# A change to a kernel

A Trainium2 kernel in raw Bass. Each change is traced through the code before it is run; then its result is given, and at the end why.

## The inputs

From the reference program:

~~~python
kernel_name = 'mk_cond_seq_d1_seqx_r4_234aa5'
~~~

The reference program's inputs, by name, type and shape:

~~~text
x: float32 [32, 64, 256]
cond_2048: float32 [32, 512]
mask_BxS_ik0: int32 [32, 64]
L0_cond_norm_scale: float32 [256]
L0_cond_norm_bias: float32 [256]
L0_cond_Wq: float32 [256, 256]
L0_cond_bq: float32 [256]
L0_cond_Wk: float32 [256, 256]
L0_cond_bk: float32 [256]
L0_cond_Wv: float32 [256, 256]
L0_cond_bv: float32 [256]
L0_cond_film_emb_W: float32 [512, 512]
L0_cond_film_emb_b: float32 [512]
L0_cond_film_norm_scale: float32 [256]
L0_cond_film_norm_bias: float32 [256]
L0_cond_film_out_W: float32 [256, 256]
L0_cond_film_out_b: float32 [256]
~~~

## The kernel

This version passes the check below. Parts that the changes do not touch are left out, as marked.

~~~python
from contextlib import ExitStack
import concourse.bass as bass
from concourse import mybir
F32 = mybir.dt.float32
F32R = mybir.dt.float32r
I32 = mybir.dt.int32
ALU = mybir.AluOpType
ACT = mybir.ActivationFunctionType
X = mybir.AxisListType.X
P = 128
EPS = 1e-5
MASKED = -1e30
MASKED_EXP = -3e38
class Unit:
    def __init__(self, pair, side):
        self.pair, self.side = pair, side
    def back(self, n):
        return Unit(self.pair + (self.side - n) // 2, (self.side - n) % 2)
    def times(self, n, plus=0):
        return self.pair * (2 * n) + (self.side * n + plus)
    def within(self, units):
        return not isinstance(self.pair, int) or 0 <= self.times(1) < units
def wait(engine, semaphore, value):
    if not isinstance(value, int) or value > 0:
        engine.wait_ge(semaphore, value)
def build(nc, x, cond, mask, norm_scale, norm_bias, wq, bq, wk, bk, wv, bv, film_w, film_b,
          film_scale, film_bias, out_w, out_b, consts, out):
    B, T, D = x.shape
    E = cond.shape[1]
    HEAD = 16
    H = D // HEAD
    KD = D // P
    KE = E // P
    TILES = 2
    UT = TILES * P
    UNITS = B * T // UT
    UB = UT // T
    TB = P // T
    PAIR = 2 * HEAD
    G = P // PAIR
    V0, K0, O0 = D, 2 * D, 3 * D
    ROWS = PAIR + 1
    STEPS = UNITS + 3
    LOOP = (4, UNITS - 2)
# ... lines 45 to 47 left out
    with ExitStack() as ctx:
        def sb(name, shape, dt=F32):
            return ctx.enter_context(nc.sbuf_tensor(name, shape, dt))
        def sem(name):
            return ctx.enter_context(nc.semaphore(name))
        def bank(name):
            return ctx.enter_context(nc.psum_tensor(name, [P, 512], F32))
        const = sb("const", [P, P + PAIR + P // HEAD])
        ident = const[:, 0:P]
        head_mask = const[:, P:P + PAIR]
        head_ones = const[:, P + PAIR:P + PAIR + P // HEAD]
        w_raw = sb("w_raw", [P, KD, 4 * D])
        w_hi = sb("w_hi", [P, KD, 4 * D], F32R)
        w_lo = sb("w_lo", [P, KD, 4 * D], F32R)
        w_full = sb("w_full", [P, KD, 4 * D])
        VECS = 6 * KD
# ... lines 64 to 71 left out
        b_rows = sb("b_rows", [ROWS, 4 * D], F32R)
        one_rows = sb("one_rows", [ROWS, P], F32R)
# ... lines 74 to 86 left out
        def two(name, shape, dt=F32):
            return [sb(f"{name}{i}", shape, dt) for i in range(2)]
        xa = two("xa", [P, TILES, D])
        xr = two("xr", [P, TILES, D])
# ... lines 91 to 99 left out
        k_max = two("k_max", [P, KD * UB])
        k_sum = two("k_sum", [P, KD * UB])
        k_rec = two("k_rec", [P, KD * UB])
        k_exp = two("k_exp", [P, KD, UT])
        k_soft = two("k_soft", [P, KD, UT])
        q_max = two("q_max", [P, TILES, H])
        q_sub = two("q_sub", [P, TILES, D])
        q_exp = two("q_exp", [P, TILES, D])
        v = two("v", [P, TILES, D])
        qk_t = two("qk_t", [P, TILES, 2, KD, P])
        a_diag = two("a_diag", [P, TB, TILES, KD, P])
        q_rec = two("q_rec", [P, TILES, H])
        y = two("y", [P, TILES, D])
        bn2 = two("bn2", [P, TILES, 6])
# ... lines 114 to 118 left out
        yn = two("yn", [P, TILES, D])
        hp = two("hp", [P, KD, UT])
        th = two("th", [P, KD, UT])
        h2 = two("h2", [P, KD, UT])
        h_hi = two("h_hi", [P, KD, UT], F32R)
        h_lo = two("h_lo", [P, KD, UT], F32R)
        res = two("res", [P, TILES, D])
        ps_z, ps_k, ps_qv0, ps_qv1, ps_t0, ps_t1, ps_a, ps_y = [bank(f"ps{i}") for i in range(8)]
        ps_qv = [ps_qv0, ps_qv1]
        ps_t = [ps_t0, ps_t1]
        ps_h = ps_t
        ps_o = ps_y
        A_COLS = TILES * KD * PAIR
        a_bank = [ps_a, ps_y]
        den_ps = ps_a[:, 256:256 + TILES * H].rearrange("p (j h) -> p j h", j=TILES)
        s_vec, s_vecps = sem("s_vec"), sem("s_vecps")
        s_const, s_cols, s_wk, s_w, s_brow, s_wo, s_mask, s_cond, s_film = map(
            sem, ["s_const", "s_cols", "s_wk", "s_w", "s_brow", "s_wo", "s_mask", "s_cond", "s_film"])
# ... lines 137 to 139 left out
        s_ctanh, s_csilu, s_ctps, s_ct, s_fps, s_f1, s_filmdone = map(
            sem, ["s_ctanh", "s_csilu", "s_ctps", "s_ct", "s_fps", "s_f1", "s_filmdone"])
# ... lines 142 to 144 left out
        bn_done, aggr_done, stats_x, rstd_x, shift_x, z_done = map(
            sem, ["bn_done", "aggr_done", "stats_x", "rstd_x", "shift_x", "z_done"])
        zt_full, zhi_done, zlo_done = map(sem, ["zt_full", "zhi_done", "zlo_done"])
        kt_full, kmax_done, kexp_done, krec_done, ksoft_done = map(
            sem, ["kt_full", "kmax_done", "kexp_done", "krec_done", "ksoft_done"])
        qv_full, qmax_done, qsub_done, qexp_done, v_done = map(
            sem, ["qv_full", "qmax_done", "qsub_done", "qexp_done", "v_done"])
        t_full, t_read = map(sem, ["t_full", "t_read"])
        a_full, a_read = map(sem, ["a_full", "a_read"])
        y_full, qrec_done, y_read = map(sem, ["y_full", "qrec_done", "y_read"])
        bn2_done, aggr2_done, stats_y, rstd_y, shift_y, yn_done = map(
            sem, ["bn2_done", "aggr2_done", "stats_y", "rstd_y", "shift_y", "yn_done"])
        h_full, film_act, film_dve, tanh_done, silu_done, hhi_done, hlo_done = map(
            sem, ["h_full", "film_act", "film_dve", "tanh_done", "silu_done", "hhi_done", "hlo_done"])
        o_full, res_done = map(sem, ["o_full", "res_done"])
        block = ctx.enter_context(nc.Block())
        def steps(engine, step):
            for s in range(LOOP[0]):
                step(Unit(s // 2, s % 2))
            with engine.Fori(LOOP[0] // 2, LOOP[1] // 2) as pair:
                step(Unit(pair, 0))
                step(Unit(pair, 1))
            for s in range(LOOP[1], STEPS):
                step(Unit(s // 2, s % 2))
        @block.sync
        def _(sp):
            def load_x(u):
                if u.within(UNITS):
                    wait(sp, z_done, u.times(TILES, -TILES))
                    sp.dma_start(xa[u.side][:], x_u[:, u.times(1)]).then_inc(x_in[u.side], 16)
            load_x(Unit(0, 0))
            for i, (vec, n) in enumerate(((norm_scale, KD), (norm_bias, KD), (film_scale, KD), (film_bias, KD),
                                          (film_b, 2 * KD))):
                sp.dma_start(vec_rows[i * KD:i * KD + n, :], vec.rearrange("(k p) -> k p", p=P)).then_inc(s_vec, 16)
            sp.dma_start(w_raw[:, :, K0:K0 + D], wk.rearrange("(k p) n -> p k n", p=P)).then_inc(s_wk, 16)
            sp.dma_start(mask_raw[64:65, :], mask.rearrange("(a b) t -> a (b t)", a=1)).then_inc(s_mask, 16)
            sp.dma_start(w_raw[:, :, 0:D], wq.rearrange("(k p) n -> p k n", p=P)).then_inc(s_w, 16)
            sp.dma_start(w_raw[:, :, V0:V0 + D], wv.rearrange("(k p) n -> p k n", p=P)).then_inc(s_w, 16)
            load_x(Unit(0, 1))
            for i, w in enumerate((bq, bv, bk, out_b)):
                sp.dma_start(b_raw[:, i * D:(i + 1) * D],
                             w.rearrange("(a n) -> a n", a=1).to_broadcast([ROWS, D])
                             ).then_inc(s_brow, 16)
            sp.dma_start(cond_s[:], cond).then_inc(s_cond, 16)
            sp.dma_start(film_raw[:], film_w.rearrange("(k p) n -> p k n", p=P)).then_inc(s_film, 16)
            sp.dma_start(w_raw[:, :, O0:O0 + D], out_w.rearrange("(k p) n -> p k n", p=P)).then_inc(s_wo, 16)
            def step(s):
                load_x(s.back(-2))
                u = s.back(2)
                if u.within(UNITS):
                    wait(sp, res_done, u.times(1, -1))
                    sp.dma_start(xr[u.side][:], x_u[:, u.times(1)]).then_inc(r_in[u.side], 16)
                u = s.back(3)
                if u.within(UNITS):
                    wait(sp, res_done, u.times(1, 1))
                    sp.dma_start(out_u[:, u.times(1)], res[u.side][:]).then_inc(stored[u.side], 16)
            steps(sp, step)
            for side in range(2):
                sp.wait_ge(stored[side], 16 * UNITS // 2)
        @block.gpsimd
        def _(pool):
            nc.gpsimd.memset(power[:], -0.5).then_inc(s_power, 1)
            nc.gpsimd.memset(tok_rows[:].bitcast(F32), 0.0).then_inc(s_zeros, 1)
            nc.gpsimd.memset(kt_rows[:].bitcast(F32), 0.0).then_inc(s_zeros, 1)
            nc.gpsimd.memset(one_rows[:].bitcast(F32), 0.0).then_inc(s_zeros, 1)
            pool.wait_ge(s_zeros, 3)
            for row in (0, 32):
                nc.gpsimd.memset(tok_rows[row:row + 1, :].bitcast(F32), 1.0).then_inc(s_zeros, 1)
                nc.gpsimd.memset(one_rows[row:row + 1, :].bitcast(F32), 1.0).then_inc(s_zeros, 1)
            nc.gpsimd.memset(kt_rows[64:65, :].bitcast(F32), 1.0).then_inc(s_zeros, 1)
            def normalise(u, stats, var, negative, scale, scale_done, offset, offset_done, used, src, dst, done):
                wait(pool, stats, u.times(1, 1))
                nc.gpsimd.tensor_tensor(scale[u.side][:], var[u.side][:], power[:], ALU.pow).then_inc(scale_done, 1)
                wait(pool, scale_done, u.times(1, 1))
                nc.gpsimd.tensor_tensor(offset[u.side][:], negative[u.side][:], scale[u.side][:],
                                        ALU.mult).then_inc(offset_done, 1)
                wait(pool, offset_done, u.times(1, 1))
                wait(pool, used, u.times(1, -1))
                for j in range(TILES):
                    nc.gpsimd.tensor_scalar(dst[u.side][:, j], src[u.side][:, j], scale[u.side][:, j:j + 1],
                                            offset[u.side][:, j:j + 1], ALU.mult, ALU.add).then_inc(done, 1)
            def z_of(u):
                normalise(u, stats_x, var_e, neg_mu, rstd, rstd_x, shift, shift_x, zt_full, xa, z, z_done)
            pool.wait_ge(s_power, 1)
            pool.wait_ge(s_zeros, 8)
            z_of(Unit(0, 0))
            z_of(Unit(0, 1))
            def step(s):
                u = s
                if u.within(UNITS):
                    wait(pool, krec_done, u.times(1, 1))
                    wait(pool, t_full, u.times(TILES, -TILES))
                    nc.gpsimd.tensor_tensor(
                        k_soft[u.side][:].rearrange("p k (b t) -> p (k b) t", t=T),
                        k_exp[u.side][:].rearrange("p k (b t) -> p (k b) t", t=T),
                        k_rec[u.side][:, :, None].to_broadcast([P, KD * UB, T]), ALU.mult).then_inc(ksoft_done, 1)
                u = s.back(2)
                if u.within(UNITS):
                    wait(pool, hhi_done, u.times(1, 1))
                    wait(pool, o_full, u.times(1, -1))
                    nc.gpsimd.tensor_tensor(h_lo[u.side][:], h2[u.side][:], h_hi[u.side][:].bitcast(F32),
                                            ALU.subtract).then_inc(hlo_done, 1)
                u = s.back(-2)
                if u.within(UNITS):
                    z_of(u)
                u = s.back(1)
                if u.within(UNITS):
                    normalise(u, stats_y, var_e2, neg_mu2, rstd2, rstd_y, shift2, shift_y, h_full, y, yn, yn_done)
            steps(pool, step)
        @block.scalar
        def _(act):
            act.dma_start(const[:], consts).then_inc(s_const, 16)
            def z_high(u):
                wait(act, zt_full, u.times(1, 1))
                wait(act, qv_full, u.times(TILES, -TILES))
                nc.scalar.activation(z_hi[u.side][:], ps_z[:].rearrange("p (k t) -> p k t", k=KD),
                                     ACT.Copy).then_inc(zhi_done, 1)
            z_high(Unit(0, 0))
            act.wait_ge(s_cond, 16)
            nc.scalar.activation(cond_t[:], cond_s[:], ACT.Tanh, scale=0.5).then_inc(s_ctanh, 1)
            def step(s):
                u = s.back(1)
                if u.within(UNITS):
                    wait(act, y_full, u.times(1, -1))
                    for j in range(TILES):
                        wait(act, t_full, u.times(TILES, j + 1))
                        nc.scalar.activation(qk_t[u.side][:, j].rearrange("p a k t -> p (a k t)"), ps_t[j][:],
                                             ACT.Copy).then_inc(t_read, 1)
                u = s
                if u.within(UNITS):
                    wait(act, kmax_done, u.times(1, 1))
                    wait(act, ksoft_done, u.times(1, -1))
                    for k in range(KD):
                        for b in range(UB):
                            n = k * UB + b
                            last = nc.scalar.activation(
                                k_exp[u.side][:, k, b * T:(b + 1) * T], ps_k[:, n * T:(n + 1) * T], ACT.Exp,
                                bias=k_max[u.side][:, n:n + 1], accum_out=k_sum[u.side][:, n:n + 1])
                    last.then_inc(kexp_done, 1)
                def v_of(u, j):
                    wait(act, qsub_done, u.times(TILES, j + 1))
                    wait(act, a_full, u.times(1, -1))
                    nc.scalar.activation(v[u.side][:, j], ps_qv[j][:, V0:V0 + D], ACT.Copy).then_inc(v_done, 1)
                if u.within(UNITS):
                    v_of(u, 0)
                u = s.back(2)
                if u.within(UNITS):
                    wait(act, h_full, u.times(1, 1))
                    wait(act, silu_done, u.times(1, -1))
                    for b in range(UB):
                        at = u.times(UB, b)
                        last = nc.scalar.activation(
                            hp[u.side][:, 0, b * T:(b + 1) * T], ps_h[0][:, b * T:(b + 1) * T], ACT.Identity,
                            bias=film_s[:, 0, bass.ds(at, 1)], scale=film_g[:, 0, bass.ds(at, 1)])
                    last.then_inc(film_act, 1)
                    wait(act, film_act, u.times(1, 1))
                    wait(act, film_dve, u.times(1, 1))
                    nc.scalar.activation(th[u.side][:], hp[u.side][:], ACT.Tanh, scale=0.5).then_inc(tanh_done, 1)
                    wait(act, silu_done, u.times(1, 1))
                    wait(act, o_full, u.times(1, -1))
                    nc.scalar.activation(h_hi[u.side][:], h2[u.side][:], ACT.Copy).then_inc(hhi_done, 1)
                u = s
                if u.within(UNITS):
                    v_of(u, 1)
                    wait(act, qsub_done, u.times(TILES, TILES))
                    wait(act, t_full, u.times(TILES, -TILES))
                    nc.scalar.activation(q_exp[u.side][:], q_sub[u.side][:], ACT.Exp).then_inc(qexp_done, 1)
                u = s.back(-1)
                if u.within(UNITS):
                    z_high(u)
            steps(act, step)
        @block.vector
        def _(dve):
            def stats(u, src, ready, ready_at, used, bn_t, bn_sem, mv_t, aggr_sem, var, negative, done):
                wait(dve, ready, ready_at)
                wait(dve, used, u.times(1, -1))
                for j in range(TILES):
                    last = nc.vector.bn_stats(bn_t[u.side][:, j], src[u.side][:, j])
                last.then_inc(bn_sem, 1)
                wait(dve, bn_sem, u.times(1, 1))
                for j in range(TILES):
                    last = nc.vector.bn_aggr(mv_t[u.side][:, j], bn_t[u.side][:, j])
                last.then_inc(aggr_sem, 1)
                wait(dve, aggr_sem, u.times(1, 1))
                nc.vector.tensor_scalar(var[u.side][:], mv_t[u.side][:, :, 1], EPS, None, ALU.add)
                nc.vector.tensor_scalar(negative[u.side][:], mv_t[u.side][:, :, 0], -1.0, None,
                                        ALU.mult).then_inc(done, 1)
            def x_stats(u):
                stats(u, xa, x_in[u.side], (u.pair + 1) * 16, shift_x, bn, bn_done, mv, aggr_done, var_e,
                      neg_mu, stats_x)
            def z_low(u):
                wait(dve, zhi_done, u.times(1, 1))
                nc.vector.tensor_tensor(z_lo[u.side][:], ps_z[:].rearrange("p (k t) -> p k t", k=KD),
                                        z_hi[u.side][:].bitcast(F32), ALU.subtract).then_inc(zlo_done, 1)
# ... lines 339 to 384 left out
            nc.vector.scalar_tensor_tensor(cond_silu[:], cond_t[:], 1.0, cond_s[:], ALU.add,
                                           ALU.mult).then_inc(s_csilu, 1)
            dve.wait_ge(s_wo, 16)
            nc.vector.tensor_scalar(w_full[:, :, O0:O0 + D], w_raw[:, :, O0:O0 + D], 0.5, None,
                                    ALU.mult).then_inc(s_full, 1)
            split(O0, 7)
            nc.vector.tensor_scalar(emb_b1[:], emb_b, 1.0, None, ALU.add).then_inc(s_f1, 1)
            dve.wait_ge(s_ctps, 1)
            nc.vector.tensor_copy(condT[:], ps_t1[:, 0:KE * B].rearrange("p (k b) -> p k b", k=KE)).then_inc(s_ct, 1)
            for side in range(2):
                last = nc.vector.memset(a_diag[side][:], 0.0)
            last.then_inc(s_f1, 1)
            dve.wait_ge(s_f1, 2)
            dve.wait_ge(s_fps, 1)
            for k in range(KD):
                nc.vector.tensor_scalar(film_1[:, k], ps_t0[:, k * B:(k + 1) * B], 0.5, emb_b1[:, k:k + 1],
                                        ALU.mult, ALU.add)
                last = nc.vector.tensor_scalar(film_2[:, k], ps_t0[:, (KD + k) * B:(KD + k + 1) * B], 0.5,
                                               emb_b[:, KD + k:KD + k + 1], ALU.mult, ALU.add)
            last.then_inc(s_f1, 1)
            dve.wait_ge(s_f1, 3)
            for k in range(KD):
                nc.vector.tensor_scalar(film_g[:, k], film_1[:, k], f_scale[:, k:k + 1], None, ALU.mult)
                last = nc.vector.scalar_tensor_tensor(film_s[:, k], film_1[:, k], f_bias[:, k:k + 1],
                                                      film_2[:, k], ALU.mult, ALU.add)
            last.then_inc(s_filmdone, 1)
            def q_of(u, j):
                wait(dve, qv_full, u.times(TILES, j + 1))
                wait(dve, qexp_done, u.times(1, -1))
                q = ps_qv[j][:, 0:D].rearrange("p (h c) -> p h c", c=HEAD)
                nc.vector.tensor_reduce(q_max[u.side][:, j], q, X, ALU.max).then_inc(qmax_done, 1)
                wait(dve, qmax_done, u.times(TILES, j + 1))
                nc.vector.tensor_tensor(q_sub[u.side][:, j].rearrange("p (h c) -> p h c", c=HEAD), q,
                                        q_max[u.side][:, j, :, None].to_broadcast([P, H, HEAD]),
                                        ALU.subtract).then_inc(qsub_done, 1)
            def step(s):
                u = s
                if u.within(UNITS):
                    wait(dve, kt_full, u.times(1, 1))
                    wait(dve, kexp_done, u.times(1, -1))
                    nc.vector.tensor_reduce(k_max[u.side][:], ps_k[:].rearrange("p (n t) -> p n t", t=T), X,
                                            ALU.max, negate=True).then_inc(kmax_done, 1)
                u = s.back(3)
                if u.within(UNITS):
                    wait(dve, o_full, u.times(1, 1))
                    wait(dve, r_in[u.side], (u.pair + 1) * 16)
                    wait(dve, stored[u.side], u.pair * 16)
                    nc.vector.tensor_tensor(res[u.side][:].rearrange("p j d -> p (j d)"), ps_o[:],
                                            xr[u.side][:].rearrange("p j d -> p (j d)"), ALU.add).then_inc(res_done, 1)
                u = s
                if u.within(UNITS):
                    q_of(u, 0)
                u = s.back(1)
                if u.within(UNITS):
                    wait(dve, a_full, u.times(1, 1))
                    wait(dve, y_full, u.times(1, -1))
                    for i in range(TB):
                        for g in range(G):
                            r = slice(g * PAIR, (g + 1) * PAIR)
                            last = nc.vector.tensor_tensor(
                                a_diag[u.side][r, i, :, :, r].rearrange("p j k c -> p (j k) c"),
                                a_bank[i][r, 0:A_COLS].rearrange("p (n c) -> p n c", c=PAIR),
                                head_mask[r, None, :].to_broadcast([PAIR, TILES * KD, PAIR]), ALU.mult)
                    last.then_inc(a_read, 1)
                u = s
                if u.within(UNITS):
                    wait(dve, kexp_done, u.times(1, 1))
                    wait(dve, ksoft_done, u.times(1, -1))
                    nc.vector.reciprocal(k_rec[u.side][:], k_sum[u.side][:]).then_inc(krec_done, 1)
                u = s.back(2)
                if u.within(UNITS):
                    wait(dve, h_full, u.times(1, 1))
                    for b in range(UB):
                        at = u.times(UB, b)
                        last = nc.vector.tensor_scalar(
                            hp[u.side][:, 1, b * T:(b + 1) * T], ps_h[1][:, b * T:(b + 1) * T],
                            film_g[:, 1, bass.ds(at, 1)], film_s[:, 1, bass.ds(at, 1)], ALU.mult, ALU.add)
                    last.then_inc(film_dve, 1)
                    wait(dve, tanh_done, u.times(1, 1))
                    wait(dve, hlo_done, u.times(1, -1))
                    nc.vector.scalar_tensor_tensor(h2[u.side][:].rearrange("p k t -> p (k t)"),
                                                   th[u.side][:].rearrange("p k t -> p (k t)"), 1.0,
                                                   hp[u.side][:].rearrange("p k t -> p (k t)"),
                                                   ALU.add, ALU.mult).then_inc(silu_done, 1)
                u = s
                if u.within(UNITS):
                    q_of(u, 1)
                u = s.back(-1)
                if u.within(UNITS):
                    z_low(u)
                u = s.back(-2)
                if u.within(UNITS):
                    x_stats(u)
                u = s.back(1)
                if u.within(UNITS):
                    wait(dve, y_full, u.times(1, 1))
                    nc.vector.reciprocal(q_rec[u.side][:], den_ps).then_inc(qrec_done, 1)
                    wait(dve, qrec_done, u.times(1, 1))
                    wait(dve, yn_done, u.times(TILES, -TILES))
                    nc.vector.tensor_tensor(
                        y[u.side][:].rearrange("p j (h c) -> p (j h) c", c=HEAD),
                        ps_y[:].rearrange("p (n c) -> p n c", c=HEAD),
                        q_rec[u.side][:].rearrange("p j h -> p (j h)")[:, :, None].to_broadcast([P, TILES * H, HEAD]),
                        ALU.mult).then_inc(y_read, 1)
                    stats(u, y, y_read, u.times(1, 1), shift_y, bn2, bn2_done, mv2, aggr2_done, var_e2,
                          neg_mu2, stats_y)
            steps(dve, step)
        @block.tensor
        def _(pe):
            def z_transposed(u):
                wait(pe, z_done, u.times(TILES, TILES))
                wait(pe, zlo_done, u.times(1, 0))
                for k in range(KD):
                    for j in range(TILES):
                        last = nc.tensor.transpose(ps_z[:, k * UT + j * P:k * UT + (j + 1) * P],
                                                   z[u.side][:, j, k * P:(k + 1) * P], ident)
                last.then_inc(zt_full, 1)
            def parts(hi, lo, other_hi, other_lo):
                return ((hi, other_hi), (hi, other_lo), (lo, other_hi))
            pe.wait_ge(s_const, 16)
# ... lines 505 to 532 left out
            def qv(u, j):
                wait(pe, qsub_done, u.times(TILES, j + 1 - TILES))
                wait(pe, v_done, u.times(TILES, j + 1 - TILES))
                t = slice(j * P, (j + 1) * P)
                nc.tensor.matmul(ps_qv[j][:], one_rows[:], b_rows[:, 0:2 * D], start=True, stop=False)
                for k in range(KD):
                    for n, (a, w) in enumerate(parts(z_hi, z_lo, w_hi, w_lo)):
                        last = nc.tensor.matmul(ps_qv[j][:], a[u.side][:, k, t], w[:, k, 0:2 * D],
                                                start=False, stop=k == KD - 1 and n == 2)
                last.then_inc(qv_full, 1)
            def step(s):
# ... lines 544 to 555 left out
                        last = nc.tensor.matmul(dst, kt_rows[:, c * P:(c + 1) * P],
                                                tok_rows[:, bass.ds(u.times(UT), UT)], start=False, stop=True)
                    last.then_inc(kt_full, 1)
                u = s.back(3)
                if u.within(UNITS):
                    wait(pe, hlo_done, u.times(1, 1))
                    y_unit = u.back(-1) if u.back(-1).within(UNITS) else u
                    wait(pe, y_read, y_unit.times(1, 1))
                    for j in range(TILES):
                        dst = ps_o[:, j * D:(j + 1) * D]
                        t = slice(j * P, (j + 1) * P)
                        for k in range(KD):
                            for n, (a, w) in enumerate(parts(h_hi, h_lo, w_hi, w_lo)):
                                nc.tensor.matmul(dst, a[u.side][:, k, t], w[:, k, O0:O0 + D],
                                                 start=k == 0 and n == 0, stop=False)
                        last = nc.tensor.matmul(dst, one_rows[:], b_rows[:, O0:O0 + D], start=False, stop=True)
                    last.then_inc(o_full, 1)
                u = s.back(1)
                if u.within(UNITS):
                    wait(pe, qexp_done, u.times(1, 1))
                    wait(pe, ksoft_done, u.times(1, 1))
                    wait(pe, film_act, u.times(1, -1))
                    wait(pe, film_dve, u.times(1, -1))
                    for j in range(TILES):
                        wait(pe, t_read, u.times(TILES, j + 1 - TILES))
                        for k in range(KD):
                            nc.tensor.transpose(ps_t[j][:, k * P:(k + 1) * P],
                                                q_exp[u.side][:, j, k * P:(k + 1) * P], ident)
                        for k in range(KD):
                            last = nc.tensor.transpose(ps_t[j][:, D + k * P:D + (k + 1) * P],
                                                       k_soft[u.side][:, k, j * P:(j + 1) * P], ident)
                        last.then_inc(t_full, 1)
                if s.within(UNITS):
                    qv(s, 0)
                if u.within(UNITS):
                    wait(pe, t_read, u.times(TILES, TILES))
                    wait(pe, v_done, u.times(TILES, TILES))
                    wait(pe, a_read, u.times(1, 0))
                    wait(pe, qrec_done, u.times(1, 0))
                    wait(pe, y_read, u.times(1, 0))
                    wait(pe, res_done, u.times(1, -1))
                    for j in range(TILES):
                        for k in range(KD):
                            for i in range(TB):
                                for g in range(G):
# ... lines 601 to 603 left out
                                    last = nc.tensor.matmul(
                                        a_bank[i][g * PAIR:(g + 1) * PAIR, at:at + PAIR], v[u.side][r, j, c],
                                        qk_t[u.side][r, j, 1].rearrange("p k t -> p (k t)")[:, c],
                                        start=True, stop=True)
                    last.then_inc(a_full, 1)
                h = s.back(2)
                if h.within(UNITS):
                    wait(pe, yn_done, h.times(TILES, TILES))
                    if not u.within(UNITS):
                        wait(pe, t_read, UNITS * TILES)
                    for k in range(KD):
                        for j in range(TILES):
                            last = nc.tensor.transpose(ps_h[k][:, j * P:(j + 1) * P],
                                                       yn[h.side][:, j, k * P:(k + 1) * P], ident)
                    last.then_inc(h_full, 1)
                if s.within(UNITS):
                    qv(s, 1)
                n = s.back(-1)
                if n.within(UNITS):
                    z_transposed(n)
                if u.within(UNITS):
                    wait(pe, a_read, u.times(1, 1))
                    for j in range(TILES):
                        for k in range(KD):
                            nc.tensor.matmul(den_ps[:, j, k * H // KD:(k + 1) * H // KD], qk_t[u.side][:, j, 0, k],
                                             head_ones, start=True, stop=True)
                        for k in range(KD):
                            for i in range(TB):
                                r = slice(i * T, (i + 1) * T)
                                last = nc.tensor.matmul(ps_y[r, j * D + k * P:j * D + (k + 1) * P],
                                                        qk_t[u.side][:, j, 0, k, r], a_diag[u.side][:, i, j, k],
                                                        start=True, stop=True)
                    last.then_inc(y_full, 1)
            steps(pe, step)
_INS = ["x", "cond_2048", "mask_BxS_ik0", "L0_cond_norm_scale", "L0_cond_norm_bias", "L0_cond_Wq", "L0_cond_bq",
        "L0_cond_Wk", "L0_cond_bk", "L0_cond_Wv", "L0_cond_bv", "L0_cond_film_emb_W", "L0_cond_film_emb_b",
        "L0_cond_film_norm_scale", "L0_cond_film_norm_bias", "L0_cond_film_out_W", "L0_cond_film_out_b"]
def kernel(**inputs):
# ... lines 642 to 646 left out
    for name in _INS:
        a = np.ascontiguousarray(inputs[name])
        arrays[name] = a
        args.append(nc.dram_tensor(name, a.shape, mybir.dt.from_np(a.dtype), kind="ExternalInput").ap())
# ... lines 651 to 654 left out
    args.append(nc.dram_tensor("consts", consts.shape, F32, kind="ExternalInput").ap())
    shape = inputs["x"].shape
    args.append(nc.dram_tensor("out", shape, F32, kind="ExternalOutput").ap())
# ... lines 658 to 660 left out
~~~

## The check

Each version is built for the chip and then run in the instruction-level simulator with its race detector on. The run must end, and the outputs must be finite and agree with the reference within bounds. A version can fail by a data race, a semaphore race, a deadlock, NaN or inf, wrong values, a read of memory that it has not written, or a refusal by the build. The simulator fills memory that was never written with NaN and refuses most reads of bytes that still belong to an earlier tile.

## Change 1, to the kernel above

~~~diff
--- before.py
+++ after.py
@@ -107,7 +107,8 @@
         q_exp = two("q_exp", [P, TILES, D])
         v = two("v", [P, TILES, D])
         qk_t = two("qk_t", [P, TILES, 2, KD, P])
-        a_diag = two("a_diag", [P, TB, TILES, KD, P])
+        a_pair = two("a_pair", [P, TB, TILES, KD, PAIR])
+        a_diag = two("a_diag", [P, TB, TILES, KD, P + G * 2])
         q_rec = two("q_rec", [P, TILES, H])
         y = two("y", [P, TILES, D])
         bn2 = two("bn2", [P, TILES, 6])
@@ -127,10 +128,10 @@
         ps_qv = [ps_qv0, ps_qv1]
         ps_t = [ps_t0, ps_t1]
         ps_h = ps_t
-        ps_o = ps_y
+        YC = P + G * 2
+        ps_yo = [ps_y, ps_a]
         A_COLS = TILES * KD * PAIR
         a_bank = [ps_a, ps_y]
-        den_ps = ps_a[:, 256:256 + TILES * H].rearrange("p (j h) -> p j h", j=TILES)
         s_vec, s_vecps = sem("s_vec"), sem("s_vecps")
         s_const, s_cols, s_wk, s_w, s_brow, s_wo, s_mask, s_cond, s_film = map(
             sem, ["s_const", "s_cols", "s_wk", "s_w", "s_brow", "s_wo", "s_mask", "s_cond", "s_film"])
@@ -150,7 +151,7 @@
         qv_full, qmax_done, qsub_done, qexp_done, v_done = map(
             sem, ["qv_full", "qmax_done", "qsub_done", "qexp_done", "v_done"])
         t_full, t_read = map(sem, ["t_full", "t_read"])
-        a_full, a_read = map(sem, ["a_full", "a_read"])
+        a_full, a_read, diag_act, diag_dve = map(sem, ["a_full", "a_read", "diag_act", "diag_dve"])
         y_full, qrec_done, y_read = map(sem, ["y_full", "qrec_done", "y_read"])
         bn2_done, aggr2_done, stats_y, rstd_y, shift_y, yn_done = map(
             sem, ["bn2_done", "aggr2_done", "stats_y", "rstd_y", "shift_y", "yn_done"])
@@ -166,6 +167,10 @@
                 step(Unit(pair, 1))
             for s in range(LOOP[1], STEPS):
                 step(Unit(s // 2, s % 2))
+        def diagonal(u, g):
+            r = slice(g * PAIR, (g + 1) * PAIR)
+            return (a_diag[u.side][r, :, :, :, r].rearrange("p i j k c -> p (i j k) c"),
+                    a_pair[u.side][r].rearrange("p i j k c -> p (i j k) c"))
         @block.sync
         def _(sp):
             def load_x(u):
@@ -230,6 +235,9 @@
             z_of(Unit(0, 0))
             z_of(Unit(0, 1))
             def step(s):
+                u = s.back(-2)
+                if u.within(UNITS):
+                    z_of(u)
                 u = s
                 if u.within(UNITS):
                     wait(pool, krec_done, u.times(1, 1))
@@ -244,9 +252,6 @@
                     wait(pool, o_full, u.times(1, -1))
                     nc.gpsimd.tensor_tensor(h_lo[u.side][:], h2[u.side][:], h_hi[u.side][:].bitcast(F32),
                                             ALU.subtract).then_inc(hlo_done, 1)
-                u = s.back(-2)
-                if u.within(UNITS):
-                    z_of(u)
                 u = s.back(1)
                 if u.within(UNITS):
                     normalise(u, stats_y, var_e2, neg_mu2, rstd2, rstd_y, shift2, shift_y, h_full, y, yn, yn_done)
@@ -262,6 +267,10 @@
             z_high(Unit(0, 0))
             act.wait_ge(s_cond, 16)
             nc.scalar.activation(cond_t[:], cond_s[:], ACT.Tanh, scale=0.5).then_inc(s_ctanh, 1)
+            def v_of(u, j):
+                wait(act, qsub_done, u.times(TILES, j + 1))
+                wait(act, a_full, u.times(1, -1))
+                nc.scalar.activation(v[u.side][:, j], ps_qv[j][:, V0:V0 + D], ACT.Copy).then_inc(v_done, 1)
             def step(s):
                 u = s.back(1)
                 if u.within(UNITS):
@@ -270,48 +279,50 @@
                         wait(act, t_full, u.times(TILES, j + 1))
                         nc.scalar.activation(qk_t[u.side][:, j].rearrange("p a k t -> p (a k t)"), ps_t[j][:],
                                              ACT.Copy).then_inc(t_read, 1)
-                u = s
-                if u.within(UNITS):
-                    wait(act, kmax_done, u.times(1, 1))
-                    wait(act, ksoft_done, u.times(1, -1))
+                if s.within(UNITS):
+                    wait(act, kmax_done, s.times(1, 1))
+                    wait(act, ksoft_done, s.times(1, -1))
                     for k in range(KD):
                         for b in range(UB):
                             n = k * UB + b
                             last = nc.scalar.activation(
-                                k_exp[u.side][:, k, b * T:(b + 1) * T], ps_k[:, n * T:(n + 1) * T], ACT.Exp,
-                                bias=k_max[u.side][:, n:n + 1], accum_out=k_sum[u.side][:, n:n + 1])
+                                k_exp[s.side][:, k, b * T:(b + 1) * T], ps_k[:, n * T:(n + 1) * T], ACT.Exp,
+                                bias=k_max[s.side][:, n:n + 1], accum_out=k_sum[s.side][:, n:n + 1])
                     last.then_inc(kexp_done, 1)
-                def v_of(u, j):
-                    wait(act, qsub_done, u.times(TILES, j + 1))
-                    wait(act, a_full, u.times(1, -1))
-                    nc.scalar.activation(v[u.side][:, j], ps_qv[j][:, V0:V0 + D], ACT.Copy).then_inc(v_done, 1)
-                if u.within(UNITS):
-                    v_of(u, 0)
-                u = s.back(2)
-                if u.within(UNITS):
-                    wait(act, h_full, u.times(1, 1))
-                    wait(act, silu_done, u.times(1, -1))
+                if u.within(UNITS):
+                    wait(act, a_read, u.times(1, 1))
+                    wait(act, y_full, u.times(1, -1))
+                    for g in range(2, G):
+                        last = nc.scalar.activation(*diagonal(u, g), ACT.Copy)
+                    last.then_inc(diag_act, 1)
+                h = s.back(2)
+                if h.within(UNITS):
+                    wait(act, h_full, h.times(1, 1))
+                    wait(act, silu_done, h.times(1, -1))
                     for b in range(UB):
-                        at = u.times(UB, b)
+                        at = h.times(UB, b)
                         last = nc.scalar.activation(
-                            hp[u.side][:, 0, b * T:(b + 1) * T], ps_h[0][:, b * T:(b + 1) * T], ACT.Identity,
+                            hp[h.side][:, 0, b * T:(b + 1) * T], ps_h[0][:, b * T:(b + 1) * T], ACT.Identity,
                             bias=film_s[:, 0, bass.ds(at, 1)], scale=film_g[:, 0, bass.ds(at, 1)])
                     last.then_inc(film_act, 1)
-                    wait(act, film_act, u.times(1, 1))
-                    wait(act, film_dve, u.times(1, 1))
-                    nc.scalar.activation(th[u.side][:], hp[u.side][:], ACT.Tanh, scale=0.5).then_inc(tanh_done, 1)
-                    wait(act, silu_done, u.times(1, 1))
-                    wait(act, o_full, u.times(1, -1))
-                    nc.scalar.activation(h_hi[u.side][:], h2[u.side][:], ACT.Copy).then_inc(hhi_done, 1)
-                u = s
-                if u.within(UNITS):
-                    v_of(u, 1)
-                    wait(act, qsub_done, u.times(TILES, TILES))
-                    wait(act, t_full, u.times(TILES, -TILES))
-                    nc.scalar.activation(q_exp[u.side][:], q_sub[u.side][:], ACT.Exp).then_inc(qexp_done, 1)
                 u = s.back(-1)
                 if u.within(UNITS):
                     z_high(u)
+                if h.within(UNITS):
+                    wait(act, film_act, h.times(1, 1))
+                    wait(act, film_dve, h.times(1, 1))
+                    nc.scalar.activation(th[h.side][:], hp[h.side][:], ACT.Tanh, scale=0.5).then_inc(tanh_done, 1)
+                if s.within(UNITS):
+                    v_of(s, 0)
+                if h.within(UNITS):
+                    wait(act, silu_done, h.times(1, 1))
+                    wait(act, o_full, h.times(1, -1))
+                    nc.scalar.activation(h_hi[h.side][:], h2[h.side][:], ACT.Copy).then_inc(hhi_done, 1)
+                if s.within(UNITS):
+                    v_of(s, 1)
+                    wait(act, qsub_done, s.times(TILES, TILES))
+                    wait(act, t_full, s.times(TILES, -TILES))
+                    nc.scalar.activation(q_exp[s.side][:], q_sub[s.side][:], ACT.Exp).then_inc(qexp_done, 1)
             steps(act, step)
         @block.vector
         def _(dve):
@@ -395,6 +406,12 @@
                 last = nc.vector.memset(a_diag[side][:], 0.0)
             last.then_inc(s_f1, 1)
             dve.wait_ge(s_f1, 2)
+            for side in range(2):
+                last = nc.vector.tensor_copy(
+                    a_diag[side][:, :, :, :, P:YC].rearrange("p i j k h -> p (i j k) h"),
+                    head_ones[:, None, :].to_broadcast([P, TB * TILES * KD, P // HEAD]))
+            last.then_inc(s_f1, 1)
+            dve.wait_ge(s_f1, 3)
             dve.wait_ge(s_fps, 1)
             for k in range(KD):
                 nc.vector.tensor_scalar(film_1[:, k], ps_t0[:, k * B:(k + 1) * B], 0.5, emb_b1[:, k:k + 1],
@@ -402,7 +419,7 @@
                 last = nc.vector.tensor_scalar(film_2[:, k], ps_t0[:, (KD + k) * B:(KD + k + 1) * B], 0.5,
                                                emb_b[:, KD + k:KD + k + 1], ALU.mult, ALU.add)
             last.then_inc(s_f1, 1)
-            dve.wait_ge(s_f1, 3)
+            dve.wait_ge(s_f1, 4)
             for k in range(KD):
                 nc.vector.tensor_scalar(film_g[:, k], film_1[:, k], f_scale[:, k:k + 1], None, ALU.mult)
                 last = nc.vector.scalar_tensor_tensor(film_s[:, k], film_1[:, k], f_bias[:, k:k + 1],
@@ -424,68 +441,79 @@
                     wait(dve, kexp_done, u.times(1, -1))
                     nc.vector.tensor_reduce(k_max[u.side][:], ps_k[:].rearrange("p (n t) -> p n t", t=T), X,
                                             ALU.max, negate=True).then_inc(kmax_done, 1)
+                u = s.back(-2)
+                if u.within(UNITS):
+                    x_stats(u)
                 u = s.back(3)
                 if u.within(UNITS):
                     wait(dve, o_full, u.times(1, 1))
                     wait(dve, r_in[u.side], (u.pair + 1) * 16)
                     wait(dve, stored[u.side], u.pair * 16)
-                    nc.vector.tensor_tensor(res[u.side][:].rearrange("p j d -> p (j d)"), ps_o[:],
-                                            xr[u.side][:].rearrange("p j d -> p (j d)"), ALU.add).then_inc(res_done, 1)
-                u = s
-                if u.within(UNITS):
-                    q_of(u, 0)
-                u = s.back(1)
-                if u.within(UNITS):
-                    wait(dve, a_full, u.times(1, 1))
-                    wait(dve, y_full, u.times(1, -1))
-                    for i in range(TB):
-                        for g in range(G):
-                            r = slice(g * PAIR, (g + 1) * PAIR)
-                            last = nc.vector.tensor_tensor(
-                                a_diag[u.side][r, i, :, :, r].rearrange("p j k c -> p (j k) c"),
-                                a_bank[i][r, 0:A_COLS].rearrange("p (n c) -> p n c", c=PAIR),
-                                head_mask[r, None, :].to_broadcast([PAIR, TILES * KD, PAIR]), ALU.mult)
-                    last.then_inc(a_read, 1)
+                    for j in range(TILES):
+                        last = nc.vector.tensor_tensor(res[u.side][:, j], ps_yo[j][:, 0:D], xr[u.side][:, j], ALU.add)
+                    last.then_inc(res_done, 1)
                 u = s
                 if u.within(UNITS):
                     wait(dve, kexp_done, u.times(1, 1))
                     wait(dve, ksoft_done, u.times(1, -1))
                     nc.vector.reciprocal(k_rec[u.side][:], k_sum[u.side][:]).then_inc(krec_done, 1)
-                u = s.back(2)
-                if u.within(UNITS):
-                    wait(dve, h_full, u.times(1, 1))
+                u = s.back(1)
+                if u.within(UNITS):
+                    wait(dve, a_full, u.times(1, 1))
+                    wait(dve, diag_act, u.times(1, -1))
+                    wait(dve, diag_dve, u.times(1, -1))
+                    for i in range(TB):
+                        last = nc.vector.tensor_tensor(
+                            a_pair[u.side][:, i].rearrange("p j k c -> p (j k) c"),
+                            a_bank[i][:, 0:A_COLS].rearrange("p (n c) -> p n c", c=PAIR),
+                            head_mask[:, None, :].to_broadcast([P, TILES * KD, PAIR]), ALU.mult)
+                    last.then_inc(a_read, 1)
+                    wait(dve, a_read, u.times(1, 1))
+                    wait(dve, y_full, u.times(1, -1))
+                    for g in range(2):
+                        last = nc.vector.tensor_copy(*diagonal(u, g))
+                    last.then_inc(diag_dve, 1)
+                h = s.back(2)
+                if h.within(UNITS):
+                    wait(dve, h_full, h.times(1, 1))
                     for b in range(UB):
-                        at = u.times(UB, b)
+                        at = h.times(UB, b)
                         last = nc.vector.tensor_scalar(
-                            hp[u.side][:, 1, b * T:(b + 1) * T], ps_h[1][:, b * T:(b + 1) * T],
+                            hp[h.side][:, 1, b * T:(b + 1) * T], ps_h[1][:, b * T:(b + 1) * T],
                             film_g[:, 1, bass.ds(at, 1)], film_s[:, 1, bass.ds(at, 1)], ALU.mult, ALU.add)
                     last.then_inc(film_dve, 1)
-                    wait(dve, tanh_done, u.times(1, 1))
-                    wait(dve, hlo_done, u.times(1, -1))
-                    nc.vector.scalar_tensor_tensor(h2[u.side][:].rearrange("p k t -> p (k t)"),
-                                                   th[u.side][:].rearrange("p k t -> p (k t)"), 1.0,
-                                                   hp[u.side][:].rearrange("p k t -> p (k t)"),
+                u = s.back(1)
+                if s.within(UNITS):
+                    q_of(s, 0)
+                u = s.back(-1)
+                if u.within(UNITS):
+                    z_low(u)
+                if h.within(UNITS):
+                    wait(dve, tanh_done, h.times(1, 1))
+                    wait(dve, hlo_done, h.times(1, -1))
+                    nc.vector.scalar_tensor_tensor(h2[h.side][:].rearrange("p k t -> p (k t)"),
+                                                   th[h.side][:].rearrange("p k t -> p (k t)"), 1.0,
+                                                   hp[h.side][:].rearrange("p k t -> p (k t)"),
                                                    ALU.add, ALU.mult).then_inc(silu_done, 1)
-                u = s
-                if u.within(UNITS):
-                    q_of(u, 1)
-                u = s.back(-1)
-                if u.within(UNITS):
-                    z_low(u)
-                u = s.back(-2)
-                if u.within(UNITS):
-                    x_stats(u)
+                if s.within(UNITS):
+                    q_of(s, 1)
                 u = s.back(1)
                 if u.within(UNITS):
                     wait(dve, y_full, u.times(1, 1))
-                    nc.vector.reciprocal(q_rec[u.side][:], den_ps).then_inc(qrec_done, 1)
+                    ys = [bank[:, 0:KD * YC].rearrange("p (k c) -> p k c", c=YC) for bank in ps_yo]
+                    for j in range(TILES):
+                        last = nc.vector.reciprocal(q_rec[u.side][:, j].rearrange("p (k h) -> p k h", k=KD),
+                                                    ys[j][:, :, P:YC])
+                    last.then_inc(qrec_done, 1)
                     wait(dve, qrec_done, u.times(1, 1))
                     wait(dve, yn_done, u.times(TILES, -TILES))
-                    nc.vector.tensor_tensor(
-                        y[u.side][:].rearrange("p j (h c) -> p (j h) c", c=HEAD),
-                        ps_y[:].rearrange("p (n c) -> p n c", c=HEAD),
-                        q_rec[u.side][:].rearrange("p j h -> p (j h)")[:, :, None].to_broadcast([P, TILES * H, HEAD]),
-                        ALU.mult).then_inc(y_read, 1)
+                    for j in range(TILES):
+                        last = nc.vector.tensor_tensor(
+                            y[u.side][:, j].rearrange("p (k h c) -> p k h c", k=KD, c=HEAD),
+                            ys[j][:, :, 0:P].rearrange("p k (h c) -> p k h c", c=HEAD),
+                            q_rec[u.side][:, j].rearrange("p (k h) -> p k h", k=KD)[:, :, :, None]
+                            .to_broadcast([P, KD, H // KD, HEAD]), ALU.mult)
+                    last.then_inc(y_read, 1)
                     stats(u, y, y_read, u.times(1, 1), shift_y, bn2, bn2_done, mv2, aggr2_done, var_e2,
                           neg_mu2, stats_y)
             steps(dve, step)
@@ -556,20 +584,6 @@
                         last = nc.tensor.matmul(dst, kt_rows[:, c * P:(c + 1) * P],
                                                 tok_rows[:, bass.ds(u.times(UT), UT)], start=False, stop=True)
                     last.then_inc(kt_full, 1)
-                u = s.back(3)
-                if u.within(UNITS):
-                    wait(pe, hlo_done, u.times(1, 1))
-                    y_unit = u.back(-1) if u.back(-1).within(UNITS) else u
-                    wait(pe, y_read, y_unit.times(1, 1))
-                    for j in range(TILES):
-                        dst = ps_o[:, j * D:(j + 1) * D]
-                        t = slice(j * P, (j + 1) * P)
-                        for k in range(KD):
-                            for n, (a, w) in enumerate(parts(h_hi, h_lo, w_hi, w_lo)):
-                                nc.tensor.matmul(dst, a[u.side][:, k, t], w[:, k, O0:O0 + D],
-                                                 start=k == 0 and n == 0, stop=False)
-                        last = nc.tensor.matmul(dst, one_rows[:], b_rows[:, O0:O0 + D], start=False, stop=True)
-                    last.then_inc(o_full, 1)
                 u = s.back(1)
                 if u.within(UNITS):
                     wait(pe, qexp_done, u.times(1, 1))
@@ -585,13 +599,35 @@
                             last = nc.tensor.transpose(ps_t[j][:, D + k * P:D + (k + 1) * P],
                                                        k_soft[u.side][:, k, j * P:(j + 1) * P], ident)
                         last.then_inc(t_full, 1)
-                if s.within(UNITS):
-                    qv(s, 0)
+                o = s.back(3)
+                if o.within(UNITS):
+                    wait(pe, hlo_done, o.times(1, 1))
+                    y_unit = o.back(-1) if o.back(-1).within(UNITS) else o
+                    wait(pe, y_read, y_unit.times(1, 1))
+                    for j in range(TILES):
+                        dst = ps_yo[j][:, 0:D]
+                        t = slice(j * P, (j + 1) * P)
+                        for k in range(KD):
+                            for n, (a, w) in enumerate(parts(h_hi, h_lo, w_hi, w_lo)):
+                                nc.tensor.matmul(dst, a[o.side][:, k, t], w[:, k, O0:O0 + D],
+                                                 start=k == 0 and n == 0, stop=False)
+                        last = nc.tensor.matmul(dst, one_rows[:], b_rows[:, O0:O0 + D], start=False, stop=True)
+                    last.then_inc(o_full, 1)
+                n = s.back(-1)
+                if n.within(UNITS):
+                    z_transposed(n)
+                h = s.back(2)
+                if h.within(UNITS):
+                    wait(pe, yn_done, h.times(TILES, TILES))
+                    for k in range(KD):
+                        wait(pe, t_read, (u if u.within(UNITS) else h).times(TILES, k + 1))
+                        for j in range(TILES):
+                            last = nc.tensor.transpose(ps_h[k][:, j * P:(j + 1) * P],
+                                                       yn[h.side][:, j, k * P:(k + 1) * P], ident)
+                    last.then_inc(h_full, 1)
                 if u.within(UNITS):
                     wait(pe, t_read, u.times(TILES, TILES))
                     wait(pe, v_done, u.times(TILES, TILES))
-                    wait(pe, a_read, u.times(1, 0))
-                    wait(pe, qrec_done, u.times(1, 0))
                     wait(pe, y_read, u.times(1, 0))
                     wait(pe, res_done, u.times(1, -1))
                     for j in range(TILES):
@@ -606,31 +642,17 @@
                                         qk_t[u.side][r, j, 1].rearrange("p k t -> p (k t)")[:, c],
                                         start=True, stop=True)
                     last.then_inc(a_full, 1)
-                h = s.back(2)
-                if h.within(UNITS):
-                    wait(pe, yn_done, h.times(TILES, TILES))
-                    if not u.within(UNITS):
-                        wait(pe, t_read, UNITS * TILES)
-                    for k in range(KD):
-                        for j in range(TILES):
-                            last = nc.tensor.transpose(ps_h[k][:, j * P:(j + 1) * P],
-                                                       yn[h.side][:, j, k * P:(k + 1) * P], ident)
-                    last.then_inc(h_full, 1)
                 if s.within(UNITS):
-                    qv(s, 1)
-                n = s.back(-1)
-                if n.within(UNITS):
-                    z_transposed(n)
-                if u.within(UNITS):
-                    wait(pe, a_read, u.times(1, 1))
-                    for j in range(TILES):
-                        for k in range(KD):
-                            nc.tensor.matmul(den_ps[:, j, k * H // KD:(k + 1) * H // KD], qk_t[u.side][:, j, 0, k],
-                                             head_ones, start=True, stop=True)
+                    for j in range(TILES):
+                        qv(s, j)
+                if u.within(UNITS):
+                    wait(pe, diag_act, u.times(1, 1))
+                    wait(pe, diag_dve, u.times(1, 1))
+                    for j in range(TILES):
                         for k in range(KD):
                             for i in range(TB):
                                 r = slice(i * T, (i + 1) * T)
-                                last = nc.tensor.matmul(ps_y[r, j * D + k * P:j * D + (k + 1) * P],
+                                last = nc.tensor.matmul(ps_yo[j][r, k * YC:(k + 1) * YC],
                                                         qk_t[u.side][:, j, 0, k, r], a_diag[u.side][:, i, j, k],
                                                         start=True, stop=True)
                     last.then_inc(y_full, 1)
~~~

### Trace

1. The diff, in order.
 - SBUF: new `a_pair`; `a_diag` rows widen from P to P+G*2.
 - PSUM: `ps_o` and `den_ps` go; `ps_yo = [ps_y, ps_a]`, `YC`.
 - Semaphores: `diag_act`, `diag_dve` added. Helper `diagonal`.
 - Pool: `z_of(s+2)` moves to the front of the step.
 - ACT: copies diagonals g=2,3; `z_high`, tanh, `v_of`, `h_hi` reordered.
 - DVE prologue: `head_ones` copied into `a_diag`; `s_f1` waits become 3 and 4.
 - DVE step: `x_stats` and `k_rec` earlier, whole-bank mask into `a_pair`, copies g=0,1, per-tile residual, reciprocal and y.
 - PE: T, then o, zt, h, A, qv(0), qv(1), y. Denominator matmuls dropped; A loses its `a_read` and `qrec_done` waits.

2. Shapes. `ps_qv[j][:]` takes `2*D` columns of a 512 bank, so D=256, KD=2, H=16, G=4. The two `a_bank` entries and four-block exp loops fit T=64, TB=2, UB=4. `YC`=136, and P//HEAD=8=G*2. A y tile uses 2*136=272 fp32 = 1088 bytes, inside one 2 KiB bank. A_COLS=128. SBUF growth is 2*1024+2*256=2560 bytes per partition; part of the allocation list is left out, so no total is formed, and the growth is small.

3. Does the merged matmul give the old values? `qk_t[:, j,0,k,r]` against 136 columns gives y in columns 0:128 and, in 128:136, the product with `head_ones`, which was the old denominator for the same k. Rows r=0:64 and 64:128 fill all partitions. Every group is a single matmul with `start=True`, so cleared has_written bits of a neighbour do no harm: the Trainium skill's PSUM page says only bits are cleared, not data. The reader takes `ys[j][:, :, P:YC]` as [128,2,8] into `q_rec[:, j]`, head k*8+h. Agreed.

4. Who writes `a_diag[..., P:YC]` before use? Memset, `s_f1` to 2, wait 2, copy, `s_f1` to 3, wait 3, film to 4, wait 4. The printed increments of `s_f1` are all DVE and in that order. Is `const` loaded when DVE reads `head_ones`? DVE has passed `dve.wait_ge(s_ctps, 1)`, the cond transpose on PE; PE's `pe.wait_ge(s_const, 16)` stands at the head of the left-out prologue. The increment line is unseen, but `condT` is copied from its PSUM result, so it comes from PE. Ordered. The (i j k) merge has uniform stride 136 and count 8.

5. `a_pair` and diagonals. Unit 0: DVE waits `a_full`>=1, writes both i blocks, `a_read`=1, waits it, copies rows 0:64. ACT waits `a_read`>=1, copies rows 64:128; disjoint partitions. Unit 2 reuses side 0: DVE waits `diag_act`>=1 and `diag_dve`>=1, so unit 0 readers are done; both copiers wait `y_full`>=1, so the unit 0 matmul has read `a_diag`. Off-diagonal zeros stay. Full-partition masking uses the same rows of `head_mask` as before; its inputs are one PSUM and one SBUF tensor, legal.

6. PSUM `ps_a`/`ps_y`, step s=5, u=4. o(2) waits `y_read`>=4 (unit 3), writes columns 0:256 of both banks. Residual reads, `res_done`=3. A(4) waits `y_read`>=4 and `res_done`>=3: unit 2 counted. Is the lost `a_read`>=4 needed? y(3) on PE waited `diag_dve`>=4, which follows `a_read`>=4. Is lost `qrec_done` needed? The y multiply waits it before `y_read`. y(4) then waits `diag_act`>=5 and `diag_dve`>=5, past both bank reads. No pair of engines meets in a bank here.

7. `ps_t`/`ps_h`. h(3) writes bank 0 after `t_read`>=2*4+1=9, bank 1 after 10: ACT has read exactly that bank. The next T(5) waits `film_act`>=4 and `film_dve`>=4, unit 3. Tail s=UNITS+1: no T runs, and h(UNITS-1) waits `t_read`>=2*UNITS-1 and 2*UNITS, both met. Could film reads of UNITS-2 still run? `yn_done` of UNITS-1 follows `stats_y`, which DVE issues after its `tanh_done` wait of UNITS-2, and tanh follows `film_act`. Closed.

8. Is there a cycle in steady step s? PE k(s) feeds DVE max; T(s-1) needs only step s-1 results; o(s-3) needs `hlo`(s-3) and `y_read`(s-2), step s-1; zt(s+1) needs `z_done`(s+1) from Pool step s-1 and z_low(s) from DVE step s-1. ACT copies T, does exp(s), so DVE passes `kexp_done`. h(s-2) needs `yn`(s-2) from Pool step s-1. A(s-1) needs `res_done`(s-3), issued on DVE before its A wait. Then `a_pair`, ACT diagonals, both films; `z_high`(s+1) has zt and `qv_full`>=2s; tanh; DVE q(s,0), z_low(s+1), h2; ACT `v_of`(s,0), `h_hi`, `v_of`(s,1). PE qv(s,1) needs only (s-1) values, y(s-1) last. Acyclic.

9. Moved loads. x_stats(s+2) waits x_in, whose DMA waits `z_done`>=2(s+2)-2, unit s, done in Pool step s-2, and `shift_x`>=s+1, same unit. SP reaches it after storing res(s-4), DVE step s-1. Pool z_of(s+2) waits `zt_full`>=s+1, PE step s-1. At s=0: `z_done`>=2 after z_of(0), `zt_full`>=1 from the prologue. `rstd` reuse by unit 2 follows `z_done`(0) through the x DMA and stats.

10. Reused SBUF after reorder: z_hi(s+1) waits qv of s-1; `hp` k=0 waits silu of h-2; `th` follows that silu wait; v waits `a_full` of s-2; `q_exp` waits `t_full` of s-2. All counts are unchanged by the reorder. In the last step, o(UNITS-1) waits `y_read`>=UNITS, met.

11. Operand legality. The y multiply has three free dims, k,h,c, with strides 136,16,1 from PSUM and q_rec broadcast last; the skill's Vector scalar-operand page names three 3-D patterns for the two-tensor form. ACT copies start at partitions 64 and 96, fp32. Names: `n` in PE's o loop is reassigned before `z_transposed`; `bank` is local to its comprehension.

12. Left out: lines 505–532, 544–555 and 601–603 of PE; the printed lines show no other waiter on `s_f1`. No fault found. The riskiest new access is o and y sharing `ps_a` with A, closed by `wait(pe, res_done, u.times(1, -1))` and `wait(pe, y_read, u.times(1, 0))`. The forecast is a pass.

Verdict before the run: it passes the check (chance of passing: 88 in 100).

### Result

The version passed the check.

## Why change 1 passed

A near version failed with a data race:

~~~text
RaceCondition: Serialization hazard (Pool instruction with Q7 core 2 reading SBUF partitions 32-47 then Pool instruction with Q7 core 0 reading SBUF partitions 32-47): the earlier instruction is Pool instruction #31 and engine Pool is only synchronized with Pool instructions through #29 when the current instruction issues; two Q7 cores both reading, or both writing, the same 16 SBUF partitions at the same time can corrupt data and hang the Pool engine (seen on trn2 hardware). Make the Pool engine wait for the earlier instruction's completion before it issues the current one.
Earlier instruction:
[cut]
~~~

From that version to this one (the hunks that bear on the fault; 3 others are left out):

~~~diff
--- before.py
+++ after.py
@@ -168,10 +168,8 @@
             for s in range(LOOP[1], STEPS):
                 step(Unit(s // 2, s % 2))
-        def diagonal(engine, u, g):
+        def diagonal(u, g):
             r = slice(g * PAIR, (g + 1) * PAIR)
-            return engine.tensor_tensor(
-                a_diag[u.side][r, :, :, :, r].rearrange("p i j k c -> p (i j k) c"),
-                a_pair[u.side][r].rearrange("p i j k c -> p (i j k) c"),
-                head_mask[r, None, :].to_broadcast([PAIR, UB * KD, PAIR]), ALU.mult)
+            return (a_diag[u.side][r, :, :, :, r].rearrange("p i j k c -> p (i j k) c"),
+                    a_pair[u.side][r].rearrange("p i j k c -> p (i j k) c"))
         @block.sync
         def _(sp):
@@ -241,11 +239,4 @@
                 if u.within(UNITS):
                     z_of(u)
-                u = s.back(1)
-                if u.within(UNITS):
-                    wait(pool, a_read, u.times(1, 1))
-                    wait(pool, y_full, u.times(1, -1))
-                    for g in range(G - 1):
-                        last = diagonal(nc.gpsimd, u, g)
-                    last.then_inc(diag_pool, 1)
                 u = s
                 if u.within(UNITS):
@@ -300,11 +291,9 @@
                     last.then_inc(kexp_done, 1)
                 if u.within(UNITS):
-                    wait(act, a_full, u.times(1, 1))
-                    wait(act, diag_pool, u.times(1, -1))
-                    wait(act, diag_dve, u.times(1, -1))
-                    for i in range(TB):
-                        last = nc.scalar.activation(a_pair[u.side][:, i].rearrange("p j k c -> p (j k c)"),
-                                                    a_bank[i][:, 0:A_COLS], ACT.Copy)
-                    last.then_inc(a_read, 1)
+                    wait(act, a_read, u.times(1, 1))
+                    wait(act, y_full, u.times(1, -1))
+                    for g in range(2, G):
+                        last = nc.scalar.activation(*diagonal(u, g), ACT.Copy)
+                    last.then_inc(diag_act, 1)
                 h = s.back(2)
                 if h.within(UNITS):
@@ -469,4 +458,20 @@
                     wait(dve, ksoft_done, u.times(1, -1))
                     nc.vector.reciprocal(k_rec[u.side][:], k_sum[u.side][:]).then_inc(krec_done, 1)
+                u = s.back(1)
+                if u.within(UNITS):
+                    wait(dve, a_full, u.times(1, 1))
+                    wait(dve, diag_act, u.times(1, -1))
+                    wait(dve, diag_dve, u.times(1, -1))
+                    for i in range(TB):
+                        last = nc.vector.tensor_tensor(
+                            a_pair[u.side][:, i].rearrange("p j k c -> p (j k) c"),
+                            a_bank[i][:, 0:A_COLS].rearrange("p (n c) -> p n c", c=PAIR),
+                            head_mask[:, None, :].to_broadcast([P, TILES * KD, PAIR]), ALU.mult)
+                    last.then_inc(a_read, 1)
+                    wait(dve, a_read, u.times(1, 1))
+                    wait(dve, y_full, u.times(1, -1))
+                    for g in range(2):
+                        last = nc.vector.tensor_copy(*diagonal(u, g))
+                    last.then_inc(diag_dve, 1)
                 h = s.back(2)
                 if h.within(UNITS):
~~~

The riskiest part is who copies the 32-partition diagonal blocks. In the near version Pool ran `diagonal(nc.gpsimd, u, g)` for `g in range(G - 1)`, so g=1 is a Pool read starting at partition 32, where Q7 core 0 serves 32-47. The message's earlier instruction has core 2 on those partitions, as a 128-partition instruction starting at 0 does. Likely it is a `tensor_scalar` of the preceding `z_of(u)`: Pool waits for `scale_done` and `offset_done` but not for `z_done`, which fits "synchronized ... through #29" with #31 open. The waits on `a_read` and `y_full` do not cover it.

Here ACT copies `for g in range(2, G)` with `nc.scalar.activation(*diagonal(u, g), ACT.Copy)`, and DVE copies g=0 and 1. Every Pool instruction left in `step` spans 128 partitions from 0, so each core keeps its own 16. The one-row memsets at 32 and 64 are fenced by `pool.wait_ge(s_zeros, 3)` and `pool.wait_ge(s_zeros, 8)`.

The message gives the deciding rule; the settled core count from the operand's start explains it. The handover holds by `wait(act, a_read, u.times(1, 1))`, and reuse of `a_pair` by DVE's waits on `diag_act` and `diag_dve`.

The trace in hindsight. The forecast was right. Steps 5 and 6 decided it: unit 2 waits `diag_act`, `diag_dve` and `y_full` at 1, and A(4) waits `y_read` 4 and `res_done` 3; both recount correctly. The trace never asked how Pool's cores map to partitions, although `z_of` moved in Pool's step; that risk closes because Pool's step instructions all start at partition 0. Step 4 places the cond transpose after `s_const` through left-out PE lines, and step 2 infers T=64 from two `a_bank` entries. The pass settles for the simulator the doubts about shared `ps_a`, the order of `head_ones` and the unformed SBUF total; the chip was not run.

To carry over. When work on a partition slice is given to Pool beside full-tile Pool instructions, recount the Q7 cores from each operand's start partition. Check that Pool waits for the earlier instruction's own completion, since waits on other engines' semaphores may not cover it.
